# Reordering the weight pairs of layer 0's second output half, with the identity-add bookkeeping and the ScalarE order that follow from it

A Trainium2 kernel in raw Bass, reviewed for correctness before it was run.

## The reference

~~~python
import numpy as np
import jax
import jax.numpy as jnp
def _softmax(x, axis=-1):
    return jax.nn.softmax(x, axis=axis)
def _gelu(x):
    return jax.nn.gelu(x, approximate=True)
def _silu(x):
    return jax.nn.silu(x)
def _sigmoid(x):
    return jax.nn.sigmoid(x)
def _layernorm(x, axis=-1, eps=1e-05):
    m = jnp.mean(x, axis=axis, keepdims=True)
    v = jnp.var(x, axis=axis, keepdims=True)
    return (x - m) / jnp.sqrt(v + eps)
def _scatter_add(tgt, idx, src, axis=0):
    return tgt.at[idx].add(src)
def _segment_sum(src, seg, n):
    return jax.ops.segment_sum(src, seg, n)
kernel_name = 'mk_cond_resid_d2_seqx_r4_1578d0'
def setup_inputs(seed: int=0):
    np.random.seed(seed)
    _w = jnp.asarray
    def _rec_inputs():
        import jax
        import jax.numpy as jnp
        _rk = jax.random.key(seed)
        x = 7.22e-05 + 1 * jax.random.normal(jax.random.fold_in(_rk, 1), (8, 256, 1024), jnp.float32)
        _lenS = 256 - jax.random.randint(jax.random.fold_in(_rk, 7), (8,), 0, max(1, 256 // 4) + 1, jnp.int32)
        _lenS2 = 256 - jax.random.randint(jax.random.fold_in(_rk, 8), (8,), 0, max(1, 256 // 4) + 1, jnp.int32)
        condB_coeff = 0.00219231 + 0.0100837 * jax.random.normal(jax.random.fold_in(_rk, 11), (8,), jnp.float32)
        itok_B_0_23 = jax.random.randint(jax.random.fold_in(_rk, 13), (8,), 0, 24, jnp.int32)
        _validS = jnp.arange(256)[None, :] < _lenS[:, None]
        _validS2 = jnp.arange(256)[None, :] < _lenS2[:, None]
        _causal = jnp.tril(jnp.ones((256, 256), dtype=bool))
        mask_Bx4096x4096_ik1 = jnp.where(jnp.ones((8, 1024, 1024), dtype=bool), 1, 0).astype(jnp.int32)
        return (x, condB_coeff, itok_B_0_23, mask_Bx4096x4096_ik1)
    x, condB_coeff, itok_B_0_23, mask_Bx4096x4096_ik1 = _rec_inputs()
    def _L0_cond_setup():
        import jax, jax.numpy as jnp
        import numpy as np
        B, S, D_IN, D_OUT = (4, 128, 1024, 1024)
        key = jax.random.key(seed)
        k1, k2, k3, k4, k5 = jax.random.split(key, 5)
        hidden_states = jax.random.normal(k1, (B, S, D_IN), dtype=jnp.float32)
        W = jax.random.normal(k2, (D_OUT, D_IN), dtype=jnp.float32) * 0.02
        b = jax.random.normal(k3, (D_OUT,), dtype=jnp.float32) * 0.02
        coeff = jax.random.normal(k4, (B,), dtype=jnp.float32) * 0.01
        mask = jax.random.randint(k5, (B, D_IN, D_OUT), 0, 2, dtype=jnp.int32)
        return {'hidden_states': hidden_states, 'W': W, 'b': b, 'coeff': coeff, 'mask': mask}
    _L0_cond_all = _L0_cond_setup()
    _L0_cond_in = {k: v for k, v in _L0_cond_all.items() if k in ('W', 'b')}
    del _L0_cond_all
    def _L1_cond_setup():
        import jax, jax.numpy as jnp
        import numpy as np
        R = 16
        ALPHA = 32
        SCALING = ALPHA / R
        SLOTS = 32
        IN_F = 1024
        OUT_F = 1024
        B, T = (8, 256)
        key = jax.random.key(seed)
        k1, k2, k3, k4, k5, k6 = jax.random.split(key, 6)
        x = jax.random.normal(k1, (B, T, IN_F), dtype=jnp.float32)
        adapter_mapping = jax.random.randint(k2, (B,), 0, SLOTS, dtype=jnp.int32)
        W = jax.random.normal(k3, (OUT_F, IN_F), dtype=jnp.float32) * 0.02
        b = jax.random.normal(k4, (OUT_F,), dtype=jnp.float32) * 0.02
        lora_As = jax.random.normal(k5, (SLOTS, IN_F, R), dtype=jnp.float32) * 0.02
        lora_Bs = jax.random.normal(k6, (SLOTS, R, OUT_F), dtype=jnp.float32) * 0.02
        return {'x': x, 'adapter_mapping': adapter_mapping, 'W': W, 'b': b, 'lora_As': lora_As, 'lora_Bs': lora_Bs}
    _L1_cond_all = _L1_cond_setup()
    _L1_cond_in = {k: v for k, v in _L1_cond_all.items() if k in ('W', 'b', 'lora_As', 'lora_Bs')}
    del _L1_cond_all
    return {'x': x, 'condB_coeff': condB_coeff, 'itok_B_0_23': itok_B_0_23, 'mask_Bx4096x4096_ik1': mask_Bx4096x4096_ik1, 'L0_cond_W': _L0_cond_in['W'], 'L0_cond_b': _L0_cond_in['b'], 'L1_cond_W': _L1_cond_in['W'], 'L1_cond_b': _L1_cond_in['b'], 'L1_cond_lora_As': _L1_cond_in['lora_As'], 'L1_cond_lora_Bs': _L1_cond_in['lora_Bs']}
def reference(x, condB_coeff, itok_B_0_23, mask_Bx4096x4096_ik1, L0_cond_W, L0_cond_b, L1_cond_W, L1_cond_b, L1_cond_lora_As, L1_cond_lora_Bs):
    import jax
    import jax.numpy as jnp
    def _L0_cond_ref(hidden_states, W, b, coeff, mask):
        import jax, jax.numpy as jnp
        import numpy as np
        B, S, D_IN, D_OUT = (4, 128, 1024, 1024)
        output = jnp.einsum('bsi,oi->bso', hidden_states, W) + b
        sign = (2 * mask - 1).astype(hidden_states.dtype)
        diff = jnp.einsum('bsi,bio->bso', hidden_states, sign)
        return output + diff * coeff[:, None, None]
    def _L1_cond_ref(x, adapter_mapping, W, b, lora_As, lora_Bs):
        import jax, jax.numpy as jnp
        import numpy as np
        R = 16
        ALPHA = 32
        SCALING = ALPHA / R
        SLOTS = 32
        IN_F = 1024
        OUT_F = 1024
        B, T = (8, 256)
        base_out = jnp.einsum('bti,oi->bto', x, W) + b
        A = lora_As[adapter_mapping]
        Bm = lora_Bs[adapter_mapping]
        lora_h = jnp.einsum('bti,bir->btr', x, A)
        lora_out = jnp.einsum('btr,bro->bto', lora_h, Bm)
        return base_out + lora_out * SCALING
    x = x + _L0_cond_ref(x, L0_cond_W, L0_cond_b, condB_coeff, mask_Bx4096x4096_ik1)
    x = x + _L1_cond_ref(x, itok_B_0_23, L1_cond_W, L1_cond_b, L1_cond_lora_As, L1_cond_lora_Bs)
    return x
_drawn_inputs = setup_inputs
def setup_inputs(seed=0):
    import zlib
    import numpy as np
    out = dict(_drawn_inputs(seed))
    spreads = {}
    factors = {'L0_cond_b': 3.411, 'L1_cond_b': 4.716}
    for name, (base, spread) in spreads.items():
        noise = np.random.default_rng([zlib.crc32(name.encode()), seed]).standard_normal(out[name].shape)
        drawn = base * np.exp(spread * noise) if base else spread * noise
        out[name] = jnp.asarray(drawn.astype(out[name].dtype))
    for name, factor in factors.items():
        out[name] = (out[name] * factor).astype(out[name].dtype)
    return out
~~~

## The kernel before

This version passed the check below.

Parts that the change does not touch are left out, as marked.

~~~python
from contextlib import ExitStack
import concourse.bass as bass
from concourse import mybir
ALU = mybir.AluOpType
ACT = mybir.ActivationFunctionType
F32 = mybir.dt.float32
F32R = mybir.dt.float32r
I32 = mybir.dt.int32
P = 128
BANK = 512
RING = 6
SCALING = 2.0
def cond_residual_two_layers(nc, x, cols, slot_ids, mask, w0, w1, b1, lora_a, lora_b, out):
    NB, XG, _, PAIR, T = x.shape
    KT = XG * PAIR
    D = KT * P
    SLOTS, _, _, R = lora_a.shape
    ST = T // P
    HALF = D // 2
    HT = KT // 2
    HALVED = 4
    FIRST = 2
    B_HI, B_ALL = 6 * R, 7 * R
    assert PAIR * T == BANK == HALF and PAIR == 2 and ST == 2 and XG == 4 and R == 16
    assert HT < RING < KT and FIRST == 2 and NB > FIRST + 1
    Y11, Y21, Y12, Y22 = range(4)
    S1, S4, V12, S3, S2 = 1, 2, 4, 5, 6
    Y_ORDER = (Y11, S3, V12, Y22, S1, S2, S4)
    W11, W12, W21, W22, T1, T2, T4 = range(7)
    T3 = W12
    T_SUMS = [(T1, k) for k in range(HT)] + [(T3, 0), (T2, 0), (T3, 1), (T2, 1), (T4, 0), (T4, 1)]
    T_ORDER = [(t, c) for t in (T1, T3, T4, T2) for c in range(2)]
    with ExitStack() as ctx:
        def sb(name, shape, dt):
            return ctx.enter_context(nc.sbuf_tensor(name, shape, dt))
        def sem(name):
            return ctx.enter_context(nc.semaphore(name))
# ... lines 38 to 56 left out
        x_at = ring_at - KT * 2 * T * 4
        x_both = nc.alloc_sbuf_tensor_at("x_both", [P, XG, 2, PAIR, T], F32, offset=x_at)
        x_two = nc.alloc_sbuf_tensor_at("x_two", [P, XG, 2, PAIR, T], F32R, offset=x_at)
        x_raw = x_both[:, :, 1]
        y_at = x_at - 7 * HT * 2 * P * 4
# ... lines 62 to 73 left out
        banks = [ctx.enter_context(nc.psum_tensor(f"bank{j}", [P, BANK], F32)) for j in range(8)]
        SETS = ((5, 6, 7, 0), (1, 2, 3, 4))
        cols_in = sem("cols_in")
        ids_in = sem("ids_in")
        b1_in = sem("b1_in")
        w0_first = [sem(f"w0_first{u}") for u in range(HALVED)]
        mask_first = [sem(f"mask_first{u}") for u in range(HALVED)]
        x_in = [sem(f"x_in{g}") for g in range(XG)]
        w0_in = [sem(f"w0_in{j}") for j in range(RING)]
        ring_in = [sem(f"ring_in{j}") for j in range(RING)]
        w1_in = [sem(f"w1_in{k}") for k in range(KT)]
        w22_in = [sem(f"w22_in{c}") for c in range(2)]
        w21_in = [sem(f"w21_in{c}") for c in range(2)]
        a_in = sem("a_in")
        b_in = sem("b_in")
        z_out = [sem(f"z_out{s}") for s in range(ST)]
        ident_zero = sem("ident_zero")
        ident_done = sem("ident_done")
        coeff_done = sem("coeff_done")
        fill_done = sem("fill_done")
        stacks_set = sem("stacks_set")
        w0_diag = sem("w0_diag")
        w1_diag = sem("w1_diag")
        t_diag = sem("t_diag")
        b1_hi_done = sem("b1_hi_done")
        b1_lo_done = sem("b1_lo_done")
        b1_done = sem("b1_done")
        a_diff_done = sem("a_diff_done")
        a_hi_done = sem("a_hi_done")
        a_lo_done = sem("a_lo_done")
        b_hi_done = sem("b_hi_done")
        b_tmp_done = sem("b_tmp_done")
        b_lo_done = sem("b_lo_done")
        w1_hi_done = sem("w1_hi_done")
        w1_lo_done = sem("w1_lo_done")
        w12_copied = sem("w12_copied")
        t_sum_done = sem("t_sum_done")
        t_hi_done = sem("t_hi_done")
        t_lo_done = sem("t_lo_done")
        x_hi_done = sem("x_hi_done")
        x_lo_done = sem("x_lo_done")
        sum_done = sem("sum_done")
        wc_hi_done = sem("wc_hi_done")
        wc_lo_done = sem("wc_lo_done")
        block_used = sem("block_used")
        y_full = sem("y_full")
        y_copied = sem("y_copied")
        y_sum_done = sem("y_sum_done")
        s_done = sem("s_done")
        y_hi_done = sem("y_hi_done")
        y_lo_done = sem("y_lo_done")
        h_full = sem("h_full")
        h_hi_done = sem("h_hi_done")
        h_lo_done = sem("h_lo_done")
        w12_read = sem("w12_read")
        p_full = sem("p_full")
        p_copied = sem("p_copied")
        p_added = sem("p_added")
        z_full = sem("z_full")
        z_done = sem("z_done")
        z_added = sem("z_added")
        out_v = out.rearrange("b (s p) n -> b s p n", p=P)
        w1_u = w1.rearrange("k p o -> p k o")
        def pair(b, u):
            return (u + PAIR) % XG if b == 0 and u < HT else u % HT
        def slot(buf, e):
            return buf[:, e % RING, :].rearrange("p (k o) -> p k o", k=PAIR)
        def entry(b, k):
            return KT * b + k
        def has_diagonal(b, k):
            return pair(b, k) // PAIR == k // HT
        def diagonals(b, k, h=1):
            if b == 0 and k < HALVED:
                return PAIR * (k - PAIR) + h + 1
            return PAIR + HT * b + (k + 1 if k < PAIR else k + 1 - HT)
        def need(eng, s, n):
            if n > 0:
                eng.wait_ge(s, n)
        def mask_landed(eng, e):
            eng.wait_ge(ring_in[e % RING], 16 * (e // RING + 1))
        def w0_landed(eng, e):
            eng.wait_ge(w0_in[e % RING], 16 * (e // RING + 1))
        def parts(b, k, h=1):
            return 2 * k + h + 1 if b == 0 and k < HALVED else KT * b + k + HALVED + 1
        def first_bank(o):
            return banks[SETS[1][o % HT]][:, 0:T]
        def layer0_bank(b, o):
            return banks[SETS[(b + o // HT) % 2][o % HT]]
        def layer1_bank(b, i):
            return banks[SETS[b % 2][i]]
        def h_bank(b):
            return banks[SETS[1][3] if b == 0 else SETS[(b + 1) % 2][0]]
        def by_rows(ap):
            return ap.rearrange("p (s t) -> p s t", s=ST)
        def y_count(b, o):
            return KT * b + o + 1
        def block_read(eng, b, k):
            if k < 0:
                b, k = b - 1, k + KT
            if k % HT == HT - 1:
                eng.wait_ge(y_full, y_count(b, k))
            else:
                eng.wait_ge(block_used, (KT - 2) * b + (k + 1 if k < HT else k))
        def winograd(b):
            return b >= FIRST
        def y_rows(o):
            return slice(Y11, Y21 + 1) if o < HT else slice(Y12, Y22 + 1)
        def y_parts(b, n):
            if winograd(b):
                return KT + XG * (FIRST - 1) + len(Y_ORDER) * (b - FIRST) + Y_ORDER.index(n) + 1
            return n + 1 if b == 0 else KT + XG * (b - 1) + n // PAIR + 1
        def s_count(b, n):
            return 4 * (b - FIRST) + (S3, S1, S2, S4).index(n) + 1
        def t_sums(t, i):
            return T_SUMS.index((t, i)) + 1
        def t_count(t, c):
            return T_ORDER.index((t, c)) + 1
        def t_raw(t):
            return w1_raw[0][:, T4] if t == T3 else w1_raw[1][:, t]
        def z_rows_of(b, i):
            return ((1, 1), (1, 0), (0, 0), (0, 1))[i] if winograd(b) else (i // 2, i % 2)
        def z_piece(b, i):
            s, n = z_rows_of(b, i)
            return z_rows[:, s, n * HALF:(n + 1) * HALF]
        def z_place(b, i):
            return (2, 1, 0, 3).index(i) + 1 if winograd(b) else i + 1
        def z_read(eng, b, i):
            if winograd(b):
                eng.wait_ge(z_added, 4 * (b - FIRST) + z_place(b, i))
            else:
                eng.wait_ge(z_done, 4 * b + z_place(b, i))
        X, V, W, Y = range(4)
        block = ctx.enter_context(nc.Block())
        @block.sync
        def _(sp):
            def load_weights(b, k):
                e = entry(b, k)
                if e >= RING:
                    block_read(sp, b, k - RING)
                j, h = pair(b, k), k // HT
                if b == 0 and k < HALVED:
                    for i in range(PAIR):
                        w0_s = w0_first[k] if i == 0 else w0_in[e % RING]
# ... lines 217 to 243 left out
            for u in range(HT):
                load_x(0, pair(0, u))
                load_weights(0, u)
            for k in range(HT):
# ... lines 248 to 254 left out
            for b in range(1, NB):
                for u in range(PAIR):
                    load_weights(b, u)
                for g in range(XG):
                    load_x(b, g)
                for u in range(PAIR, RING):
# ... lines 261 to 273 left out
        def _(pool):
# ... lines 275 to 280 left out
            pool.tensor_scalar(coeff_two[:], coeff_all, 2.0, None, ALU.mult).then_inc(coeff_done, 1)
            pool.tensor_scalar(coeff_neg[:], coeff_all, -1.0, None, ALU.mult).then_inc(coeff_done, 1)
            def w0_diagonal(b, k):
                e = entry(b, k)
                for i in range(PAIR):
                    if b == 0 and k < HALVED and i == 0:
                        pool.wait_ge(w0_first[k], 16)
                    else:
                        w0_landed(pool, e)
                    at = (PAIR * pair(b, k) + i) % HT * P
                    blk = slot(w0_at, e)[:, i, at:at + P]
                    ins = pool.tensor_tensor(blk, blk, ident[:], ALU.add)
                    if b == 0 and k < HALVED or i == PAIR - 1:
                        ins.then_inc(w0_diag, 1)
            def w1_diagonal(k):
                pool.wait_ge(w1_in[k], 16)
                blk = w1_raw[1][:, W11 if k < HT else W22, k % HT, (k % HT) * P:(k % HT + 1) * P]
                pool.tensor_tensor(blk, blk, ident[:], ALU.add).then_inc(w1_diag, 1)
            def lora_a_diff(b):
                pool.wait_ge(a_in, 16 * (b + 1))
                need(pool, a_lo_done, b)
                pool.tensor_tensor(a_raw[:, KT:KT + HT, :], a_raw[:, HT:KT, :], a_raw[:, 0:HT, :],
                                   ALU.subtract).then_inc(a_diff_done, 1)
            def lora_a_low(b):
                pool.wait_ge(a_hi_done, b + 1)
                pool.tensor_tensor(a_parts[:, :, 1, :], a_raw[:], a_parts[:, :, 0, :].bitcast(F32),
                                   ALU.subtract).then_inc(a_lo_done, 1)
            def lora_b_low(b, n):
                if n == 0:
                    pool.wait_ge(a_lo_done, b + 1)
                pool.wait_ge(b_tmp_done, 2 * b + n + 1)
                cols = slice(n * HALF, (n + 1) * HALF)
                pool.tensor_tensor(b_stack[B_HI:B_ALL, cols], b_raw[B_HI:B_ALL, cols],
                                   b_tmp[B_HI:B_ALL, :].bitcast(F32), ALU.subtract).then_inc(b_lo_done, 1)
            w0_diagonal(0, PAIR)
            w0_diagonal(0, PAIR + 1)
            for k in range(HT):
                w1_diagonal(k)
            pool.wait_ge(w1_diag, HT)
            pool.wait_ge(b1_in, 16)
            pool.tensor_copy(b1_parts[:, 0, :], b1_raw[:]).then_inc(b1_hi_done, 1)
            pool.wait_ge(b1_hi_done, 1)
            pool.tensor_tensor(b1_parts[:, 1, :], b1_raw[:], b1_parts[:, 0, :].bitcast(F32),
                               ALU.subtract).then_inc(b1_lo_done, 1)
            pool.wait_ge(stacks_set, 2)
            pool.dma_start(b_stack[B_ALL:B_ALL + 1, :], b1_parts[:, 0, :]).then_inc(b1_done, 16)
            pool.wait_ge(b1_lo_done, 1)
            pool.dma_start(b_stack[B_ALL + 1:B_ALL + 2, :], b1_parts[:, 1, :]).then_inc(b1_done, 16)
            w0_diagonal(0, KT - 2)
            w0_diagonal(0, KT - 1)
            lora_a_diff(0)
            for k in range(HT, KT):
                w1_diagonal(k)
            lora_a_low(0)
            lora_b_low(0, 0)
            pool.wait_ge(b_lo_done, 1)
            w0_diagonal(1, 0)
            w0_diagonal(1, 1)
            pool.wait_ge(w0_diag, diagonals(1, 1))
            lora_b_low(0, 1)
            for b in range(1, NB):
                pool.wait_ge(b_lo_done, 2 * b)
                w0_diagonal(b, KT - 2)
                w0_diagonal(b, KT - 1)
                if b + 1 < NB:
                    w0_diagonal(b + 1, 0)
                    w0_diagonal(b + 1, 1)
                lora_a_diff(b)
                lora_a_low(b)
                lora_b_low(b, 0)
                lora_b_low(b, 1)
        @block.tensor
        def _(pe):
            def warm_up(n):
                for _ in range(n):
                    pe.transpose(banks[SETS[0][0]][:, 0:P], ident[:], ident[:])
            def first_high(u, i, o):
                w = slot(wc_hi, entry(0, u))[:, i, (o % HT) * P:(o % HT + 1) * P]
                for n in range(2):
                    pe.matmul(first_bank(o), w, x_two[:, pair(0, u), n, i, :], start=(u % HT == 0 and i == 0 and n == 0), stop=False,
                              skip_group_check=True)
            def first_low(u, i, o):
                last = u % HT == HT - 1 and i == PAIR - 1
                w = slot(wc_lo, entry(0, u))[:, i, (o % HT) * P:(o % HT + 1) * P]
                ins = pe.matmul(first_bank(o), w, x_two[:, pair(0, u), 0, i, :], start=False, stop=last, skip_group_check=True)
                if last:
                    ins.then_inc(y_full, 1)
                return ins
            def layer0_first(h):
                outs = range(HT * h, HT * (h + 1))
                if h == 1:
                    pe.wait_ge(y_lo_done, y_parts(0, HT - 1))
                for u in outs:
                    pe.wait_ge(x_lo_done, u % HT + 1)
                    for n, blocks in enumerate([[i] for i in range(PAIR)] if u < HALVED or u % HT == HT - 1 else [range(PAIR)]):
                        pe.wait_ge(wc_hi_done, parts(0, u, n) if u < HALVED else parts(0, u))
                        for part in [[o] for o in outs] if u % HT == HT - 1 and blocks[0] == PAIR - 1 else [outs]:
                            for i in blocks:
                                for o in part:
                                    first_high(u, i, o)
                            pe.wait_ge(wc_lo_done, parts(0, u, n) if u < HALVED else parts(0, u))
                            for i in blocks:
                                for o in part:
                                    ins = first_low(u, i, o)
                    if u % HT < HT - 1:
                        ins.then_inc(block_used, 1)
            def bank_free(b, o):
                i = o % HT
                if o >= HT:
                    z_read(pe, b - 1, i)
                elif b == 1:
                    pe.wait_ge(y_lo_done, y_parts(0, HT + i))
                    if i == 3:
                        pe.wait_ge(h_lo_done, 1)
                else:
                    pe.wait_ge(y_sum_done, KT * (b - 2) + HT + i + 1)
                    if i == 0:
                        pe.wait_ge(h_lo_done, b)
            def unit_high(b, u, k, o):
                if k == 0:
                    bank_free(b, o)
                w = slot(wc_hi, entry(b, u))[:, k % PAIR, (o % HT) * P:(o % HT + 1) * P]
                pe.matmul(layer0_bank(b, o)[:, 0:2 * T], w, x_two[:, k // PAIR, :, k % PAIR, :], start=(k == 0), stop=False,
                          skip_group_check=True)
            def unit_low(b, u, k, o):
                w = slot(wc_lo, entry(b, u))[:, k % PAIR, (o % HT) * P:(o % HT + 1) * P]
                ins = pe.matmul(layer0_bank(b, o)[:, 0:T], w, x_two[:, k // PAIR, 0, k % PAIR, :], start=False, stop=(k == KT - 1),
                                skip_group_check=True)
                if k == KT - 1:
                    ins.then_inc(y_full, 1)
                return ins
            def layer0_units(b, units):
                h = units[0] // HT
                outs = range(HT * h, HT * (h + 1))
                for u in units:
                    pe.wait_ge(x_lo_done, XG * b + u % HT + 1)
                    pe.wait_ge(wc_hi_done, parts(b, u))
                    for k in range(PAIR * (u % HT), PAIR * (u % HT + 1)):
                        for o in outs:
                            unit_high(b, u, k, o)
                for u in units:
                    pe.wait_ge(wc_lo_done, parts(b, u))
                    ks = range(PAIR * (u % HT), PAIR * (u % HT + 1))
                    if u % HT < HT - 1:
                        for k in ks:
                            for o in outs:
                                ins = unit_low(b, u, k, o)
                        ins.then_inc(block_used, 1)
                    else:
                        for o in outs:
                            for k in ks:
                                unit_low(b, u, k, o)
            def layer0_half(b, h):
                if b > FIRST:
                    n = HT if h == 1 else PAIR
                    for u in range(HT * h, HT * (h + 1), n):
                        layer0_units(b, range(u, u + n))
                    return
                for u in range(HT * h, HT * (h + 1)):
                    pe.wait_ge(x_lo_done, XG * b + u % HT + 1)
                    pe.wait_ge(wc_hi_done, parts(b, u))
                    for k in range(PAIR * (u % HT), PAIR * (u % HT + 1)):
                        outs = range(HT * h, HT * (h + 1))
                        for part in [[o] for o in outs] if k == KT - 1 else [outs]:
                            for o in part:
                                unit_high(b, u, k, o)
                            pe.wait_ge(wc_lo_done, parts(b, u))
                            for o in part:
                                ins = unit_low(b, u, k, o)
                    if u % HT < HT - 1:
                        ins.then_inc(block_used, 1)
            def product(bank, q, j, k, start):
                for n, (yp, wp) in enumerate(((0, 0), (0, 1), (1, 0))):
                    ins = pe.matmul(bank[:], y_two[:, q, k, yp, :], w1_two[wp][:, j, k, :],
                                    start=(start and k == 0 and n == 0), stop=False, skip_group_check=True)
                return ins
            def plain(b, i, k):
                s, n = z_rows_of(b, i)
                j = k // HT
                return product(layer1_bank(b, i), 2 * j + s, PAIR * j + n, k % HT, j == 0)
            def low_rank(hs, q, a, k, start):
                return pe.matmul(hs, a_parts[:, a, :, :], y_two[:, q, k, :, :], start=start, stop=False,
                                 skip_group_check=True)
            def plain_low_rank(b):
                pe.wait_ge(a_lo_done, b + 1)
                for k in range(KT):
                    ins = low_rank(h_bank(b)[0:2 * R, :], y_rows(k), k, k % HT, k == 0)
                ins.then_inc(h_full, 1)
            def winograd_low_rank(b):
                pe.wait_ge(a_lo_done, b + 1)
# ... lines 471 to 473 left out
                for k in range(HT):
                    low_rank(hs[:, 0:2 * P], V12, HT + k, k, False)
                for k in range(HT):
                    ins = low_rank(hs[:, 2 * P:4 * P], Y22, KT + k, k, False)
                ins.then_inc(h_full, 1)
            def close(b, i):
                pe.wait_ge(h_hi_done, 3 * (b + 1))
# ... lines 481 to 486 left out
                pe.matmul(layer1_bank(b, i)[:], h_stack[:, s * P:(s + 1) * P], b_stack[:, n * HALF:(n + 1) * HALF],
                          start=False, stop=True, skip_group_check=True).then_inc(z_full, 1)
            def all_banks(k, yp, wp):
                h = k // HT
                for i in range(4):
                    s, half = z_rows_of(0, i)
                    pe.matmul(layer1_bank(0, i)[:], y_two[:, PAIR * h + s, k % HT, yp, :],
                              w1_two[wp][:, PAIR * h + half, k % HT, :], start=(k == 0 and yp == wp), stop=False,
                              skip_group_check=True)
            def low_weights(k):
# ... lines 497 to 512 left out
            def layer1_plain(b):
                for k in range(0, HT, PAIR):
                    pe.wait_ge(y_lo_done, y_parts(b, k))
                    for i in range(4):
                        pe.wait_ge(y_sum_done, KT * (b - 1) + i + 1)
                        plain(b, i, k)
                        ins = plain(b, i, k + 1)
                if b == FIRST - 1:
                    ins.then_inc(w12_read, 1)
                pe.wait_ge(y_lo_done, y_parts(b, KT - 1))
                plain_low_rank(b)
# ... lines 524 to 529 left out
            def layer1_winograd(b):
                def whole(i, q, j, start):
# ... lines 532 to 534 left out
                    for k in range(HT):
                        ins = product(layer1_bank(b, i), q, j, k, start)
                    return ins
                copied = 3 * (b - FIRST)
                pe.wait_ge(y_sum_done, KT * (b - 1) + HT)
# ... lines 540 to 542 left out
                pe.wait_ge(p_copied, copied + 2)
                whole(V, Y22, T4, False)
                pe.wait_ge(y_lo_done, y_parts(b, S1))
                pe.wait_ge(y_sum_done, KT * (b - 1) + HT + 1)
                winograd_low_rank(b)
                whole(Y, S1, T1, True).then_inc(p_full, 1)
                pe.wait_ge(p_copied, copied + 1)
                whole(X, S2, T2, False).then_inc(p_full, 1)
                close(b, W)
                close(b, V)
                pe.wait_ge(y_lo_done, y_parts(b, S4))
                pe.wait_ge(p_added, b - FIRST + 1)
                for k in range(HT):
                    product(layer1_bank(b, Y), S4, W22, k, False)
                    if k == PAIR - 1:
                        pe.wait_ge(p_copied, copied + 3)
# ... lines 559 to 575 left out
        def _(act):
            def weights_high(b, k):
                e = entry(b, k)
                for lo, hi in ((0, HALF), (HALF, D)) if b == 0 and k < HALVED else ((0, D),):
                    act.wait_ge(sum_done, parts(b, k, lo // HALF))
                    act.activation(wc_hi[:, e % RING, lo:hi], sums[:, e % RING, lo:hi], ACT.Identity,
# ... lines 582 to 599 left out
            def x_high(b, g):
                g = pair(b, g)
                act.wait_ge(x_in[g], 16 * (b + 1))
                act.activation(x_two[:, g, 0], x_raw[:, g], ACT.Copy).then_inc(x_hi_done, 1)
            def y_high_first(o):
                act.wait_ge(y_full, o + 1)
                act.activation(y_two[:, y_rows(o), o % HT, 0, :], by_rows(first_bank(o)), ACT.Identity,
                               bias=b0_cols[:, o:o + 1]).then_inc(y_hi_done, 1)
            def y_copy(b, o):
                act.wait_ge(y_full, y_count(b, o))
                act.activation(y_raw[:, y_rows(o), o % HT, 1, :], by_rows(layer0_bank(b, o)[:, T:2 * T]), ACT.Identity,
                               bias=b0_cols[:, o:o + 1]).then_inc(y_copied, 1)
            def y_high_pair(b, g):
# ... lines 613 to 641 left out
            def store(b, s, lo=0, hi=D):
                for i in range(4):
                    rows, n = z_rows_of(b, i)
                    if rows == s and lo <= n * HALF < hi:
                        z_read(act, b, i)
                act.dma_start(out_v[b, s][:, lo:hi], z_rows[:, s, lo:hi]).then_inc(z_out[s], 16)
# ... lines 648 to 658 left out
            act.dma_start(cols_all[:], cols).then_inc(cols_in, 16)
            act.dma_start(slot(mask_at, 0)[:, 0, :], mask[0, pair(0, 0), 0][:, 0, :]).then_inc(mask_first[0], 16)
            x_high(0, 0)
            act.wait_ge(fill_done, 2)
            act.activation(h_stack[B_HI:P, :], fill_ones[B_HI:P, :], ACT.Copy).then_inc(stacks_set, 1)
            act.activation(b_stack[B_HI:P, :], fill_zeros[B_HI:P, :], ACT.Copy).then_inc(stacks_set, 1)
            act.wait_ge(coeff_done, 2)
            weights_high(0, 0)
            x_high(0, 1)
            act.dma_start(ids[:], slot_ids).then_inc(ids_in, 16)
            act.dma_start(b1_raw[:], b1).then_inc(b1_in, 16)
            weights_high(0, 1)
            for u in range(2, HT):
                x_high(0, u)
                weights_high(0, u)
            act.wait_ge(cols_in, 16)
            w1_high(0)
# ... lines 676 to 684 left out
            for u in range(HT, KT):
                weights_high(0, u)
            lora_a_high(0)
            w1_high(HT)
# ... lines 689 to 694 left out
            lora_b_copy(0, 1)
            weights_high(1, 0)
            x_high(1, 0)
            x_high(1, 1)
            weights_high(1, 1)
            h_high(0)
            x_high(1, 2)
            x_high(1, 3)
            weights_high(1, 2)
            weights_high(1, 3)
            for i in range(4):
                z_copy(0, i)
            for u in range(HT, KT - 1):
                weights_high(1, u)
            store(0, 0)
            store(0, 1)
            t_high(T1, 0)
            for o in range(HT - 1):
                y_copy(1, o)
            weights_high(1, KT - 1)
            y_copy(1, HT - 1)
            y_high_pair(1, 0)
# ... lines 717 to 725 left out
            lora_b_copy(1, 1)
            weights_high(2, 0)
            weights_high(2, 1)
            h_high(1)
            weights_high(2, 2)
            weights_high(2, 3)
            for g in range(XG):
                x_high(2, g)
            t_high(T3, 0)
            z_copy(1, 0)
            t_high(T3, 1)
            for i in range(1, 4):
                z_copy(1, i)
            weights_high(2, 4)
            t_high(T4, 0)
            weights_high(2, 5)
            t_high(T4, 1)
            weights_high(2, KT - 2)
            store(1, 0)
            store(1, 1)
            y_copy(2, 0)
            y_copy(2, 1)
            weights_high(2, KT - 1)
            y_copy(2, 2)
            y_copy(2, 3)
            y_high(2, Y11)
            y_high(2, S3)
            t_high(T2, 0)
            t_high(T2, 1)
            lora_a_high(2)
            for o in range(HT, KT):
                y_copy(2, o)
            y_high(2, V12)
            y_high(2, Y22)
            lora_b_high(2)
            lora_b_copy(2, 0)
            p_copy(2, 0)
            y_high(2, S1)
            p_copy(2, 1)
            y_high(2, S2)
            y_high(2, S4)
            lora_b_copy(2, 1)
            def next_high(b):
                if b + 1 < NB:
                    weights_high(b + 1, 0)
                    weights_high(b + 1, 1)
                    if b == FIRST:
                        h_high(b)
                    x_high(b + 1, 0)
                    x_high(b + 1, 1)
                if b == FIRST:
                    p_copy(b, 2)
                else:
                    h_high(b)
                if b + 1 < NB:
                    weights_high(b + 1, PAIR)
                    x_high(b + 1, 2)
                    x_high(b + 1, 3)
                if b > FIRST:
                    p_copy(b, 2)
                if b + 1 < NB:
                    weights_high(b + 1, HT - 1)
                    weights_high(b + 1, HT)
                    weights_high(b + 1, HT + 1)
            next_high(FIRST)
            for b in range(FIRST + 1, NB):
                weights_high(b, KT - 2)
                store(b - 1, 0)
                store(b - 1, 1)
                for o in range(HT):
                    y_copy(b, o)
                weights_high(b, KT - 1)
                y_high(b, Y11)
                y_high(b, S3)
                lora_b_high(b)
                lora_b_copy(b, 0)
                lora_a_high(b)
                for o in range(HT, KT):
                    y_copy(b, o)
                y_high(b, V12)
                y_high(b, Y22)
                lora_b_copy(b, 1)
                p_copy(b, 0)
                y_high(b, S1)
                p_copy(b, 1)
                y_high(b, S2)
                y_high(b, S4)
                next_high(b)
            store(NB - 1, 0, 0, HALF)
            store(NB - 1, 1)
            store(NB - 1, 0, HALF, D)
            for s in range(ST):
                act.wait_ge(z_out[s], 16 * (NB + 1 - s))
        @block.vector
        def _(dve):
            def weights_sum(b, k, h=None):
                e = entry(b, k)
                lo, hi = (0, D) if h is None else (HALF * h, HALF * (h + 1))
                if h == 0:
                    dve.wait_ge(mask_first[k], 16)
                else:
                    mask_landed(dve, e)
                if has_diagonal(b, k):
                    dve.wait_ge(w0_diag, diagonals(b, k) if h is None else diagonals(b, k, h))
                elif h == 0:
                    dve.wait_ge(w0_first[k], 16)
                else:
                    w0_landed(dve, e)
                dve.scalar_tensor_tensor(out=sums[:, e % RING, lo:hi], in0=mask_at[:, e % RING, lo:hi],
                                         scalar=coeff_two[:, b:b + 1], in1=w0_at[:, e % RING, lo:hi],
                                         op0=ALU.mult, op1=ALU.add).then_inc(sum_done, 1)
            def weights_low(b, k, h=None):
                lo, hi = (0, D) if h is None else (HALF * h, HALF * (h + 1))
                n = parts(b, k) if h is None else parts(b, k, h)
                dve.wait_ge(wc_hi_done, n)
                dve.wait_ge(sum_done, n)
                e = entry(b, k)
                dve.scalar_tensor_tensor(out=wc_lo[:, e % RING, lo:hi], in0=sums[:, e % RING, lo:hi],
                                         scalar=coeff_neg[:, b:b + 1], in1=wc_hi[:, e % RING, lo:hi].bitcast(F32),
                                         op0=ALU.add, op1=ALU.subtract).then_inc(wc_lo_done, 1)
            def step(b, k):
                if k < KT - 1:
                    weights_sum(b, k + 1)
                weights_low(b, k)
            def w1_low(k):
                dve.wait_ge(w1_hi_done, k + 1)
                if k < HT:
                    dve.wait_ge(t_sum_done, t_sums(T1, k))
                    dve.wait_ge(w12_copied, k + 1)
                j = PAIR * (k // HT)
                dve.tensor_tensor(w1_two[1][:, j:j + PAIR, k % HT, :], w1_raw[1][:, j:j + PAIR, k % HT, :],
                                  w1_two[0][:, j:j + PAIR, k % HT, :].bitcast(F32),
                                  ALU.subtract).then_inc(w1_lo_done, 1)
            def w22_diagonal(c):
                dve.wait_ge(w22_in[c], 16)
                for k in range(PAIR * c, PAIR * (c + 1)):
                    blk = t_raw(T2)[:, k, k * P:(k + 1) * P]
                    ins = dve.tensor_tensor(blk, blk, ident[:], ALU.add)
                ins.then_inc(t_diag, 1)
            def t1_sum(k):
                dve.wait_ge(w1_in[k], 16)
# ... lines 867 to 888 left out
            def x_low(b, g):
                dve.wait_ge(x_hi_done, XG * b + g + 1)
                g = pair(b, g)
                dve.tensor_tensor(x_two[:, g, 1], x_raw[:, g], x_two[:, g, 0].bitcast(F32), ALU.subtract).then_inc(x_lo_done, 1)
            def y_low_first(o):
                dve.wait_ge(y_hi_done, o + 1)
# ... lines 895 to 897 left out
            def y_sum(b, o):
                dve.wait_ge(y_copied, KT * (b - 1) + o + 1)
                ys = y_raw[:, y_rows(o), o % HT, 1, :]
                dve.tensor_tensor(ys, by_rows(layer0_bank(b, o)[:, 0:T]), ys, ALU.add).then_inc(y_sum_done, 1)
            def y_low_pair(b, g):
                dve.wait_ge(y_hi_done, y_parts(b, PAIR * g))
# ... lines 904 to 1032 left out
            t_low(T1, 1)
            for g in range(XG):
                x_low(2, g)
            weights_low(2, 3)
# ... lines 1037 to 1120 left out
def kernel(x, condB_coeff, itok_B_0_23, mask_Bx4096x4096_ik1, L0_cond_W, L0_cond_b, L1_cond_W, L1_cond_b,
# ... lines 1122 to 1124 left out
    from concourse.bass_utils import run_bass_kernel_spmd
    nc = bacc.Bacc("TRN2", target_bir_lowering=False, num_devices=1, dynamic_dma_scratch_size=1024)
    x, w0, w1, la = (np.asarray(a) for a in (x, L0_cond_W, L1_cond_W, L1_cond_lora_As))
    NB, T, D = x.shape
    KT = D // P
    given = {"x": x.reshape(NB, T, KT // 2, 2, P).transpose(0, 2, 4, 3, 1),
# ... lines 1131 to 1134 left out
             "lora_a": la.reshape(la.shape[0], KT, P, la.shape[2]).transpose(0, 2, 1, 3), "lora_b": np.tile(np.asarray(L1_cond_lora_Bs), (1, 7, 1))}
    arrays, args = {}, []
    for name, a in given.items():
        a = np.ascontiguousarray(a)
        arrays[f"in_{name}"] = a
        args.append(nc.dram_tensor(f"in_{name}", a.shape, mybir.dt.from_np(a.dtype), kind="ExternalInput").ap())
    args.append(nc.dram_tensor("out", (NB, T, D), F32, kind="ExternalOutput").ap())
# ... lines 1142 to 1145 left out
~~~

## The change

For every batch after the first, the second output half now takes its input pairs in the order 2, 3, 0, 1, so the blocks that carry the residual identity come at units 4 and 5 instead of 6 and 7. GpSimd adds the identity to those blocks earlier, and TensorE picks its x operand through `pair(b, u)` so that weights and activations stay matched. `diagonals` is rewritten for the new unit numbers. In the steady loop, ScalarE rounds the last weight unit before it copies the first-half results out of PSUM.

~~~diff
--- before.py
+++ after.py
@@ -134,9 +134,9 @@
         z_added = sem("z_added")
         out_v = out.rearrange("b (s p) n -> b s p n", p=P)
         w1_u = w1.rearrange("k p o -> p k o")
         def pair(b, u):
-            return (u + PAIR) % XG if b == 0 and u < HT else u % HT
+            return (u + PAIR) % XG if (u < HT if b == 0 else u >= HT) else u % HT
         def slot(buf, e):
             return buf[:, e % RING, :].rearrange("p (k o) -> p k o", k=PAIR)
         def entry(b, k):
             return KT * b + k
@@ -144,9 +144,11 @@
             return pair(b, k) // PAIR == k // HT
         def diagonals(b, k, h=1):
             if b == 0 and k < HALVED:
                 return PAIR * (k - PAIR) + h + 1
-            return PAIR + HT * b + (k + 1 if k < PAIR else k + 1 - HT)
+            if b == 0:
+                return k + 1 - PAIR
+            return HT * b + (k + 1 if k < PAIR else k + 1 - PAIR)
         def need(eng, s, n):
             if n > 0:
                 eng.wait_ge(s, n)
         def mask_landed(eng, e):
@@ -339,10 +341,10 @@
             pool.wait_ge(w0_diag, diagonals(1, 1))
             lora_b_low(0, 1)
             for b in range(1, NB):
                 pool.wait_ge(b_lo_done, 2 * b)
-                w0_diagonal(b, KT - 2)
-                w0_diagonal(b, KT - 1)
+                w0_diagonal(b, HT)
+                w0_diagonal(b, HT + 1)
                 if b + 1 < NB:
                     w0_diagonal(b + 1, 0)
                     w0_diagonal(b + 1, 1)
                 lora_a_diff(b)
@@ -399,13 +401,13 @@
             def unit_high(b, u, k, o):
                 if k == 0:
                     bank_free(b, o)
                 w = slot(wc_hi, entry(b, u))[:, k % PAIR, (o % HT) * P:(o % HT + 1) * P]
-                pe.matmul(layer0_bank(b, o)[:, 0:2 * T], w, x_two[:, k // PAIR, :, k % PAIR, :], start=(k == 0), stop=False,
+                pe.matmul(layer0_bank(b, o)[:, 0:2 * T], w, x_two[:, pair(b, u), :, k % PAIR, :], start=(k == 0), stop=False,
                           skip_group_check=True)
             def unit_low(b, u, k, o):
                 w = slot(wc_lo, entry(b, u))[:, k % PAIR, (o % HT) * P:(o % HT + 1) * P]
-                ins = pe.matmul(layer0_bank(b, o)[:, 0:T], w, x_two[:, k // PAIR, 0, k % PAIR, :], start=False, stop=(k == KT - 1),
+                ins = pe.matmul(layer0_bank(b, o)[:, 0:T], w, x_two[:, pair(b, u), 0, k % PAIR, :], start=False, stop=(k == KT - 1),
                                 skip_group_check=True)
                 if k == KT - 1:
                     ins.then_inc(y_full, 1)
                 return ins
@@ -791,11 +793,11 @@
             for b in range(FIRST + 1, NB):
                 weights_high(b, KT - 2)
                 store(b - 1, 0)
                 store(b - 1, 1)
+                weights_high(b, KT - 1)
                 for o in range(HT):
                     y_copy(b, o)
-                weights_high(b, KT - 1)
                 y_high(b, Y11)
                 y_high(b, S3)
                 lora_b_high(b)
                 lora_b_copy(b, 0)
~~~

## The check

The check is the build for the chip, then a run in the instruction-level simulator with its race detector on. The run must end, and the outputs must be finite and agree with the reference within bounds. The ways it can end:

A. it passes
B. a data race: two accesses to the same memory (SBUF, PSUM or DRAM) that nothing orders, a PSUM bank conflict among them
C. a semaphore race: a wait that different increments can meet, or an increment or clear that is not ordered with a wait and can change what the wait sees
D. deadlock or hang: instructions wait on each other for ever, whether the build finds the cycle, the simulator stops, or the run times out
E. NaN or inf turns up in an output or on the way
F. wrong values: finite, but they differ from the reference by more than the check allows
G. a read of memory that was never written or still holds another tile's data, or an access out of bounds
H. the build refuses the kernel: no space, an operand or instruction that the hardware rules do not allow, or a check of the builder such as low-precision accumulation
I. the chip stops the program with an error

## The review, before the run

**Mapping.** For b ≥ 1, units 0..3 use pairs 0, 1, 2, 3 and units 4..7 use 2, 3, 0, 1. `has_diagonal` is then true for k = 0, 1, 4, 5. GpSimd now runs `w0_diagonal(b, HT)` and `w0_diagonal(b, HT + 1)`, which matches. The block column `(PAIR * pair(b, k) + i) % HT * P` still follows the pair. Batch 0 is unchanged.

**Matmul operands.** `unit_high` and `unit_low` read `x_two[:, pair(b, u), ...]`, the pair that `load_weights` fetched. `start=(k == 0)` and `stop=(k == KT - 1)` go by position, so the first and last matmuls of each group are still right. The `x_lo_done` wait uses `u % HT`. TensorE has already waited for all four pairs in the first half, so this is safe.

**Count of `w0_diag` (least trusted).** GpSimd is the only incrementer, in this order:
- (0,2) and (0,3) give two increments each, because `b == 0 and k < HALVED or i == PAIR - 1` fires for both i. The count reaches 4.
- (0,6) gives 5 and (0,7) gives 6.
- (1,0) gives 7 and (1,1) gives 8.
- (1,4) gives 9, (1,5) gives 10, (2,0) gives 11 and (2,1) gives 12.

The batch 0 branch `k + 1 - PAIR` yields 5 and 6, which is right. The later branch is `HT * b + (k + 1 if k < PAIR else k + 1 - PAIR)`:
- (1,0) waits for 5 and needs 7.
- (1,1) waits for 6 and needs 8.
- (1,4) waits for 7 and needs 9.
- (2,0) waits for 9 and needs 11.

The old formula had a leading `PAIR +` for the two extra increments of batch 0, and it gave 7 for (1,0). Every wait from batch 1 on is two too low.

**What the short wait exposes.** In `weights_sum`, a unit with a diagonal waits only for its mask and for `w0_diag`. The `elif`/`else` skips `w0_landed`.

For (1,0), entry 8, slot 2, the value 5 is met once (0,6) is done. VectorE may then read `w0_at[:, 2, :]` while GpSimd's `pool.tensor_tensor(blk, blk, ident[:], ALU.add)` rewrites the diagonal block. The mask's semaphore `ring_in[2]` says nothing about GpSimd's add.

**Other ordering.** After (1,0) and (1,1), GpSimd's next signal is `b_lo_done` = 2, needed before batch 0's final layer-1 results. ScalarE runs `weights_high(1, 0)` and `weights_high(1, 1)` before `h_high(0)`, and both depend on these VectorE sums. No chain can carry GpSimd's completion back to VectorE in time. The race is present whatever the timing.

**x reuse.** Pairs 0 and 1 are now last read by units 6 and 7. The body of `load_x` is not shown and is unchanged. If it releases pair g after unit HT + g, the load for b ≥ 2 also overwrites x still in use. This is a second suspicion of the same kind.

**ScalarE move.** `weights_high(b, KT - 1)` needs the sum of unit 7, whose ring slot is freed by unit (b, 1). That is earlier than the `y_full` that `y_copy` needs. It could hang only if VectorE does `y_sum(b, ...)` before `weights_sum(b, 7)`, and that code is not shown. The shortened diagonal waits cannot add a hang.

**Build, shapes, numerics.** Operand shapes are unchanged, and so are the PSUM regions. Summation order changes only by a rotation. Slot 2 has been written before, so a stale read would be finite, but the detector should report the unordered accesses first.

Chances: A 3%, B 88%, C 2%, D 3%, E 0.5%, F 2.5%, G 0.5%, H 0.3%, I 0.2%.

Forecast: B

## The result

The version failed with a data race.

~~~text
RaceCondition: Single-core race (core 0)
READ(ring_raw_53) without proper synchronization with prior op WRITE(ring_raw_53) which is Pool instruction #33, but this READ is only synchronized with Pool instructions through #28.
Prior Instruction I-563 :  PL TensorTensor wait:S[w0_in2]>=32 out=[dt.float32@ring_raw_53_set+2048:[[12288, 128], [1, 128]]] in=[dt.float32@ring_raw_53_set+2048:[[12288, 128], [1, 128]], dt.float32@ident_set:[[128, 128], [1, 128]]] op=AluOpType.add 
Current Instruction I-4129 : DVE TensorScalarPtr wait:S[w0_diag]>=5 out=[dt.float32@ring_raw_53_set+8192:[[12288, 128], [1, 1024]]] in=[dt.int32@ring_raw_53_set+8192:[[12288, 128], [1, 1024]], dt.float32@coeff_two_set+1:[[8, 128], [1, 1]], dt.float32@ring_raw_53_set+2048:[[12288, 128], [1, 1024]]] op0=AluOpType.mult reverse0=False op1=AluOpType.add reverse1=False apply_transpose=False is_tensor_scalar_addr=False is_scalar_tensor_tensor=True is_tensor_tensor_scan=False negate_second_output=False  update:S[sum_done]++1
~~~

## The repair

A later version passed the same check. Against the failing version:

~~~diff
--- before.py
+++ after.py
@@ -139,21 +139,19 @@
         def slot(buf, e):
             return buf[:, e % RING, :].rearrange("p (k o) -> p k o", k=PAIR)
         def entry(b, k):
             return KT * b + k
         def has_diagonal(b, k):
             return pair(b, k) // PAIR == k // HT
         def diagonals(b, k, h=1):
             if b == 0 and k < HALVED:
                 return PAIR * (k - PAIR) + h + 1
-            if b == 0:
-                return k + 1 - PAIR
-            return HT * b + (k + 1 if k < PAIR else k + 1 - PAIR)
+            return PAIR + HT * b + (k + 1 if k < PAIR else k + 1 - (HT if b == 0 else PAIR))
         def need(eng, s, n):
             if n > 0:
                 eng.wait_ge(s, n)
         def mask_landed(eng, e):
             eng.wait_ge(ring_in[e % RING], 16 * (e // RING + 1))
         def w0_landed(eng, e):
             eng.wait_ge(w0_in[e % RING], 16 * (e // RING + 1))
         def parts(b, k, h=1):
             return 2 * k + h + 1 if b == 0 and k < HALVED else KT * b + k + HALVED + 1
@@ -788,21 +786,21 @@
                 if b + 1 < NB:
                     weights_high(b + 1, HT - 1)
                     weights_high(b + 1, HT)
                     weights_high(b + 1, HT + 1)
             next_high(FIRST)
             for b in range(FIRST + 1, NB):
                 weights_high(b, KT - 2)
                 store(b - 1, 0)
                 store(b - 1, 1)
-                weights_high(b, KT - 1)
                 for o in range(HT):
                     y_copy(b, o)
+                weights_high(b, KT - 1)
                 y_high(b, Y11)
                 y_high(b, S3)
                 lora_b_high(b)
                 lora_b_copy(b, 0)
                 lora_a_high(b)
                 for o in range(HT, KT):
                     y_copy(b, o)
                 y_high(b, V12)
                 y_high(b, Y22)
~~~

## Which parts matter

Each of these was run through the same check:

- only the part of the repair at lines 148 to 150 (from `if b == 0:`) of the failing version: passed the check
- only the part of the repair at lines 797 to 800 (from `weights_high(b, KT - 1)`) of the failing version: failed with a data race, as before

## Why

**The fault.** It is the new last line of `diagonals`: `return HT * b + (k + 1 if k < PAIR else k + 1 - PAIR)`. It dropped the leading `PAIR +` of the old line.

That constant counted the two extra increments of batch 0. In `w0_diagonal` the condition `b == 0 and k < HALVED or i == PAIR - 1` signals for both blocks of units (0, 2) and (0, 3), so those two units raise `w0_diag` to 4. After them every unit signals once:

| unit | count after it | failing version waits for |
|---|---|---|
| (0, 6) | 5 | 5 |
| (0, 7) | 6 | 6 |
| (1, 0) | 7 | 5 |
| (1, 1) | 8 | 6 |
| (1, 4) | 9 | 7 |
| (1, 5) | 10 | 8 |
| (2, 0) | 11 | 9 |

For batch 0, `PAIR` and `- HT` combine into `- PAIR`, so its separate branch is right. For later batches the change from `- HT` to `- PAIR` was needed, because the diagonal units moved from 6, 7 to 4, 5. It did not replace the leading `PAIR`.

**The message.** The VectorE instruction reads `coeff_two_set+1`, which is b = 1, and `ring_raw_53_set+2048`. The slots are 1024 elements wide, so this is slot 2 of the w0 ring, which in batch 1 holds entry 8, unit (1, 0), and later entry 14, unit (1, 6), which has no diagonal to wait for. Its wait is `S[w0_diag]>=5`, the value the table gives.

The prior GpSimd instruction waits for `S[w0_in2]>=32`, which is `16 * (8 // 6 + 1)`. It writes 128 columns at the same offset 2048, so it is the first identity add of unit (1, 0).

The value 5 is reached at the second block of (0, 6), well before that add. Nothing then orders the VectorE read after the write.

`has_diagonal` also sends `weights_sum` past `w0_landed`. The GpSimd signal was therefore also the intended evidence that the w0 DMA had landed. The tool names only the GpSimd write.

**The repair.** The new return line gives `PAIR + HT * b + ...` and subtracts `HT` for batch 0 and `PAIR` otherwise. Its values are 5, 6, 7, 8, 9, 10, 11 for the rows above.

From batch 1 on, each wait is now met only after the unit's second identity add, and each add follows its own `w0_in` wait. This cures the ordering. It does not merely silence the check. It also corrects `pool.wait_ge(w0_diag, diagonals(1, 1))`, which had fallen from 8 to 6.

The other hunk moves `weights_high(b, KT - 1)` back behind the `y_copy` loop. It has nothing to do with the fault: alone it failed with a data race as before, and the `diagonals` hunk alone passed.

That passing run keeps the reordered pairs, the new matmul operands and the ScalarE move. All of them are sound under this check.

**Not settled.** The number #28 in the message cannot be derived, since most of VectorE's code, and so its other waits, is left out. The message printed holds one report, so it does not show whether later units or the w0 DMA would have been reported too.

## On a chip

By the code, yes. VectorE may sum weights before the identity is added, and the residual would then be wrong with no error raised. The Trainium skill's "Trainium Architecture — The Big Picture" says the engines are ordered only through semaphores and calls unsynchronised access a real hazard; whether the timing would go wrong on a given run is not shown.

## The review in hindsight

The review was right, and the step that decided it was counting every increment of `w0_diag` in GpSimd's order and setting the counts against the formula: "(1,0) waits for 5 and needs 7." It traced the gap to the lost `PAIR +` and to the double signals of units (0, 2) and (0, 3). It named entry 8 in slot 2 and GpSimd's add as an unordered write, which the tool then reported with the same wait value.

One step claimed more than it had. "No chain can carry GpSimd's completion back to VectorE in time" was stated although most of the VectorE block is left out. The result bears it out for this read, but the visible code alone could not.

The two side suspicions, x reuse under the reordered pairs and a hang from the ScalarE move, were held open because `load_x` and VectorE's order are left out. The run with only the `diagonals` hunk kept both changes and passed, so neither was a fault under this check.

## What to carry to other kernels

When a change rewrites a function that turns a loop position into a semaphore value, list the increments in the order the producer issues them and compare every wait with that list, past the special first trip. A constant that stands for extra increments in the first batch belongs to every later batch as well, as long as the semaphore keeps counting and is not cleared in between. Check also what else the wait stood for: here the branch that waited on `w0_diag` skipped the DMA's own wait.
